# A change to a kernel

A Trainium2 kernel in raw Bass. Each change is traced through the code before it is run; then its result is given, and at the end why.

## The inputs

From the reference program:

~~~python
kernel_name = 'mk_macaron_d1_jaxref_r4_7d0880'
~~~

The reference program's inputs, by name, type and shape:

~~~text
L0_attn_x: float32 [2, 2048, 256]
L0_attn_norm1_scale: float32 [256]
L0_attn_norm2_scale: float32 [256]
L0_attn_Wq: float32 [256, 256]
L0_attn_bq: float32 [256]
L0_attn_Wk: float32 [256, 256]
L0_attn_bk: float32 [256]
L0_attn_Wv: float32 [256, 256]
L0_attn_bv: float32 [256]
L0_attn_Wg: float32 [256, 256]
L0_attn_bg: float32 [256]
L0_attn_Wo: float32 [256, 256]
L0_attn_bo: float32 [256]
L0_attn_router_W: float32 [256, 8]
L0_attn_router_b: float32 [8]
L0_attn_W1: float32 [8, 256, 1024]
L0_attn_b1: float32 [8, 1024]
L0_attn_W2: float32 [8, 1024, 256]
L0_attn_b2: float32 [8, 256]
L0_ffn_gate_w: float32 [16, 256]
L0_ffn_up_w: float32 [16, 1024, 256]
L0_ffn_up_b: float32 [16, 1024]
L0_ffn_gw: float32 [16, 1024, 256]
L0_ffn_gb: float32 [16, 1024]
L0_ffn_down_w: float32 [16, 256, 1024]
L0_ffn_down_b: float32 [16, 256]
L0_ffn_sh_gate_w: float32 [512, 256]
L0_ffn_sh_up_w: float32 [512, 256]
L0_ffn_sh_down_w: float32 [256, 512]
~~~

## The kernel

This version passes the check below. Parts that the changes do not touch are left out, as marked.

~~~python
from contextlib import ExitStack
import numpy as np
import concourse.bass as bass
from concourse import mybir
P = 128
ALU = mybir.AluOpType
ACT = mybir.ActivationFunctionType
AX = mybir.AxisListType
# ... lines 9 to 14 stand in the diff
BATCH, SEQ, D = 2, 2048, 256
N = BATCH * SEQ
T = N // P
K = D // P
EPS = 1e-5
FFN_E, FFN_F, FFN_CAP, SHARED_F = 16, 1024, N // 16 * 2, 512
MOE_E, MOE_F, MOE_CAP = 8, 1024, int(1.25 * (8 * 1024 / 8))
HEADS, DK, CHUNK = 16, 16, 64
HALF = P // DK
# ... lines 24 to 30 stand in the diff
C_RESET = C_SLOTHI + 16
C_ROW = C_RESET + T
C_MASK = C_ROW + 1
C_ALL = C_MASK + P + HALF
class Scope(ExitStack):
# ... lines 36 to 39 left out
    def sb(self, name, shape, dt=F32):
        return self.enter_context(self.nc.sbuf_tensor(f"{self.tag}_{name}", shape, dt))
    def ps(self, name, shape=(P, 512), dt=F32):
        return self.enter_context(self.nc.psum_tensor(f"{self.tag}_{name}", list(shape), dt))
    def sem(self, name):
        self.sems.append(self.nc.alloc_semaphore(name=f"{self.tag}_{name}"))
        return self.sems[-1]
# ... lines 47 to 50 left out
class Chain:
    def __init__(self, eng, sem):
        self.eng, self.sem, self.base, self.n = eng, sem, 0, 0
    def at(self, base):
        self.base, self.n = base, 0
    def step(self, ins, apart=False):
        ins.then_inc(self.sem, 1)
        self.n += 1
        if apart:
            wait_apart(self.eng, self.sem, self.base + self.n)
        else:
            self.eng.wait_ge(self.sem, self.base + self.n)
def wait_apart(eng, sem, value):
    eng.wait_ge(sem, value)
    eng.nop(nofuse=True)
# ... lines 66 to 76 left out
        for lag, step in stages:
# ... lines 78 to 87 left out
def norm_and_score(nc, tag, x_in, gate_w, consts, h_rows, x_all, ht_hi, ht_lo, logits, w_dram, w_hi, w_lo):
    E = gate_w.shape[2]
    with Scope(nc, tag) as s:
        ident = s.sb("ident", [P, P])
        gate = s.sb("gate", [P, K, E])
# ... lines 93 to 98 left out
        PIECE = raw.shape[1] // G
# ... lines 100 to 103 left out
        const_in, x_in_s = s.sem("const_in"), [s.sem(f"x_in{b}") for b in range(2)]
# ... lines 105 to 109 left out
        dve_own, pool_own, half_done = s.sem("dve_own"), s.sem("pool_own"), s.sem("half_done")
        block = s.enter_context(nc.Block())
        def group(arr, q, u):
            return arr[:, ds((q * 2 + u) * GT, GT), :]
        def tile(arr, q, u, t):
            return arr[:, ds((q * 2 + u) * GT + t, 1), :].rearrange("p t d -> p (t d)")
# ... lines 116 to 122 stand in the diff
            sp.dma_start(gate[:], gate_w).then_inc(const_in, 16)
            def load(q, u):
                sp.wait_ge(stat_done, q * 2 + (u + 1))
                sp.dma_start(group(x_all, q, u), rows_of(x_in, q, u)).then_inc(x_in_s[u], 16)
            def store(q, u):
                sp.wait_ge(h_done, q * 2 + (u + 3))
                sp.dma_start(rows_of(h_rows, q, u), h[:, u]).then_inc(h_out[u], 16)
            pipelined(sp, G, [(0, load), (1, store)])
            for u in range(2):
                sp.wait_ge(h_out[u], 16 * (G // 2) + 16)
        @block.gpsimd
        def _(pool):
            pool.memset(neg_half[:], -0.5).then_inc(half_done, 1)
            pool.wait_ge(half_done, 1)
            def root(q, u):
                g = q * 2 + u
                wait_apart(pool, stat_done, g + 3)
                wait_apart(pool, h_done, g + 1)
                pool.tensor_scalar(var_eps[:, u], mv[:, u, :, 1], EPS, None, ALU.add).then_inc(pool_own, 1)
                pool.wait_ge(pool_own, g + 1)
                pool.tensor_tensor(rstd[:, u], var_eps[:, u], neg_half[:], ALU.pow).then_inc(rstd_done, 1)
            def weights_low_part(q, u):
                wait_apart(pool, w_hi_done, 1)
                at = ds((q * 2 + u) * PIECE, PIECE)
                pool.tensor_tensor(w_lo[:].rearrange("p f w -> p (f w)")[:, at], raw[:, at],
                                   as_f32(w_hi[:].rearrange("p f w -> p (f w)")[:, at]), ALU.subtract
                                   ).then_inc(w_lo_done, 1)
            pipelined(pool, G, [(0, root), (3, weights_low_part)])
            pool.wait_ge(w_lo_done, G)
        @block.tensor
        def _(pe):
            pe.wait_ge(const_in, 32)
            def turn(q, u):
                g = q * 2 + u
                pe.wait_ge(h_done, g + 3)
                pe.wait_ge(hi_done, g + 1)
                for k in range(K):
                    for t in range(GT):
                        ins = pe.transpose(turned[u][:, k, t * P:(t + 1) * P], h[:, u, t, k * P:(k + 1) * P], ident[:])
                ins.then_inc(turn_done, 1)
            def score(q, u):
                g = q * 2 + u
                pe.wait_ge(ht_done, g + 1)
                pe.wait_ge(logit_done, g + 1)
                for t in range(GT):
                    for k in range(K):
                        ins = pe.matmul(scored[u][:, t, :], ht[:, u, k, t * P:(t + 1) * P], gate[:, k, :],
                                        start=(k == 0), stop=(k == K - 1))
                ins.then_inc(score_done, 1)
            pipelined(pe, G, [(1, turn), (2, score)])
        @block.scalar
        def _(act):
            act.dma_start(raw[:].rearrange("p (f w) -> p f w", f=w_hi.shape[1]),
                          w_dram.rearrange("f p w -> p f w")).then_inc(w_in, 16)
            act.wait_ge(w_in, 16)
            act.copy(w_hi[:].rearrange("p f w -> p (f w)"), raw[:]).then_inc(w_hi_done, 1)
            def copy_turned(q, u):
                g = q * 2 + u
                act.wait_ge(turn_done, g + 3)
                act.wait_ge(score_done, g + 1)
                act.wait_ge(lo_done, g + 1)
                for k in range(K):
                    ins = act.copy(ht[:, u, k, :], turned[u][:, k, :])
                ins.then_inc(ht_done, 1)
                for k in range(K):
                    ins = act.copy(ht_hi[:, k, columns(q, u)], turned[u][:, k, :])
                ins.then_inc(hi_done, 1)
            pipelined(act, G, [(1, copy_turned)])
        @block.vector
        def _(dve):
# ... lines 193 to 231 left out
def shared_and_search(nc, tag, w_hi, w_lo, x_all, ht_hi, ht_lo, logits, low, high, acc_out):
    E = FFN_E
    F_T = SHARED_F // P
    with Scope(nc, tag) as s:
        ones = s.sb("ones", [P, P], BF16)
        at_least = s.sb("at_least", [P, E, T], BF16)
        twice = s.sb("twice", [P, E, T])
        part = s.sb("part", [P, E])
# ... lines 240 to 259 left out
        dve_own = s.sem("dve_own")
        block = s.enter_context(nc.Block())
# ... lines 262 to 268 left out
        def _(sp):
            with sp.Fori(0, G // 2) as i:
                for b in range(2):
                    g = i * 2 + b
                    sp.wait_ge(out_done, g + 2)
                    sp.dma_start(acc_out[ds(g * (GT * P), GT * P), :].rearrange("(t p) d -> p t d", p=P),
                                 out[:, b]).then_inc(out_stored[b], 16)
            for b in range(2):
                sp.wait_ge(out_stored[b], 16 * (G // 2) + 16)
        @block.gpsimd
        def _(pool):
            pool.wait_ge(ends_done, 1)
            pool.partition_all_reduce(ends_all[:].rearrange("p a e -> p (a e)"),
                                      ends[:].rearrange("p a e -> p (a e)"), P,
                                      bass.bass_isa.ReduceOp.max).then_inc(ends_all_done, 1)
            def low_part(n, f):
                pool.wait_ge(act_hi_done, n + 1)
                pool.tensor_tensor(act_lo[:, f % 2], act_f[:, f % 2], as_f32(act_hi[:, f % 2]),
                                   ALU.subtract).then_inc(act_done, 1)
            with pool.Fori(0, G) as g:
                for f in range(F_T):
                    low_part(g * F_T + f, f)
        @block.tensor
        def _(pe):
            pe.wait_ge(ones_done, 1)
            def down(g, n, f):
# ... lines 295 to 297 left out
                for t in range(GT):
                    last = product(pe, ps_down[:, t, :],
# ... lines 300 to 303 left out
            def into(g, f):
                pe.wait_ge(act_done, g * F_T + (f + 1))
                for j, ps in enumerate((ps_gate, ps_up)):
                    for k in range(K):
                        w0 = (j * K + k) * P
                        last = product(pe, ps[f % 2][:], [w[:, f, w0:w0 + P] for w in (w_hi, w_lo)],
# ... lines 310 to 329 left out
        def _(act):
            with act.Fori(0, G // 2) as i:
                for b in range(2):
                    for f in range(F_T):
                        n = (i * 2 + b) * F_T + f
                        act.wait_ge(gu_done, n + 1)
                        act.wait_ge(act_done, n + 1)
                        act.activation(silu[:, f % 2], ps_gate[f % 2][:], ACT.Silu).then_inc(silu_done, 1)
        @block.vector
        def _(dve):
# ... lines 340 to 345 left out
            dve.memset(ones[:], 1.0).then_inc(ones_done, 1)
# ... lines 347 to 349 left out
            dve.tensor_scalar(ends[:, 1], ends[:, 1], -1.0, None, ALU.mult).then_inc(ends_done, 1)
# ... lines 351 to 356 left out
            def compare():
# ... lines 358 to 361 left out
                dve.tensor_copy(part_b[:], part[:]).then_inc(part_done, 1)
# ... lines 363 to 381 left out
            def one(g, b, last):
# ... lines 383 to 392 left out
                for t in range(0, GT, 2):
                    ins = dve.scalar_tensor_tensor(out[:, b, t:t + 2], ps_down[:, t:t + 2, :], 0.5,
                                                   x_all[:, ds(g * GT + t, 2), :], ALU.mult, ALU.add)
                ins.then_inc(out_done, 1)
                if not last:
# ... lines 398 to 407 stand in the diff
    else:
        best, best_i = largest
# ... lines 410 to 477 stand in the diff
            for r in range(ROUNDS):
                flat = sel_b[:, r].rearrange("p e t -> p (e t)")
                pe.wait_ge(sel_done, r + 1)
# ... lines 481 to 507 stand in the diff
                dve.wait_ge(prefix_done, r + 1)
                own.step(dve.tensor_copy(part[:], ps_total[r][:]))
                own.step(dve.tensor_tensor_scan(summed[:].rearrange("p e t -> p (e t)"),
                                                reset[:].rearrange("p e t -> p (e t)"),
                                                part[:].rearrange("p e t -> p (e t)"), 0.0, ALU.mult, ALU.add))
                own.step(dve.tensor_tensor(before[:], summed[:], part[:], ALU.subtract))
                own.step(dve.tensor_tensor(before[:], ps_before[r][:], before[:], ALU.add))
            if expert_chooses:
                own.step(dve.tensor_tensor(sel[:], logits[:], high[:].unsqueeze(2).to_broadcast(by_expert), ALU.is_ge))
                ask(0, sel)
# ... lines 518 to 523 stand in the diff
                left = counts[:].unsqueeze(2).to_broadcast(by_expert)
                own.step(dve.tensor_tensor(part[:], tie_pos[:], left, ALU.is_lt))
                own.step(dve.tensor_tensor(tie[:], tie[:], part[:], ALU.mult))
                own.step(dve.tensor_tensor(sel[:], sel[:], tie[:], ALU.add))
                own.step(dve.tensor_tensor(part[:], tie_pos[:], left, ALU.min))
                own.step(dve.tensor_tensor(pos[:], pos[:], part[:], ALU.add))
# ... lines 530 to 535 stand in the diff
                                               best_f[:, c, :].unsqueeze(1).to_broadcast(by_expert), ALU.is_equal))
                own.step(dve.tensor_tensor(sel[:], gate[:], tie[:], ALU.add))
                ask(0, sel)
                dve.wait_ge(gate_ready, 1)
                own.step(dve.tensor_scalar(share[:, 1], ratio[:], 1.0, None, ALU.add))
                own.step(dve.reciprocal(share[:, 0], share[:, 1]))
                own.step(dve.tensor_tensor(share[:, 1], share[:, 0], ratio[:], ALU.mult))
# ... lines 543 to 594 stand in the diff
    S = F_T * C
    IN = (2 if gated else 1)
    W = IN * K * P + D
    NI = NT // 2
    NMISC = 2 if gated else 1
    ITEM_AT = {4: 0, 6: 1} if gated else {13: 0, 15: 1, 17: 2, 19: 3, 21: 4}
# ... lines 601 to 603 left out
    A_RING = 4
    assert len(ITEM_AT) == NI and S % A_RING == 0 and F_T % RAW_RING == 0 and NI % NMISC == 0
    with Scope(nc, tag) as s:
        ident = s.sb("ident", [P, P])
        raw = s.sb("raw", [P, RAW_RING, W])
# ... lines 609 to 615 stand in the diff
        act_f = s.sb("act_f", [P, 2, 512])
        act_hi, act_lo = s.sb("act_hi", [P, A_RING, 512], F32R), s.sb("act_lo", [P, A_RING, 512], F32R)
        out = s.sb("out", [P, 2, NT, D])
        gcol = s.sb("gcol", [P, 2, NT])
# ... lines 620 to 623 left out
        const_in = s.sem("const_in")
# ... lines 625 to 627 left out
        rows_in, turned, xt_done = s.sem("rows_in"), s.sem("turned"), s.sem("xt_done")
        in_done, silu_done, act_done, down_done = (s.sem(n) for n in ("in_done", "silu_done", "act_done", "down_done"))
        read_out, out_done, scattered = s.sem("read_out"), s.sem("out_done"), s.sem("scattered")
        landed, gates_set = s.sem("landed"), s.sem("gates_set")
        dve_own, pool_own = s.sem("dve_own"), s.sem("pool_own")
        block = s.enter_context(nc.Block())
# ... lines 634 to 641 left out
        def _(sp):
            sp.dma_start(ident[:], consts[:, C_IDENT:C_IDENT + P]).then_inc(const_in, 16)
            def one(e, b, left):
                sp.wait_ge(out_done, e + 1)
                sp.dma_start(bias[:, b], bias_dram[ds(e, 1)].rearrange("e p c -> (e p) c")).then_inc(bias_in[b], 16)
                sp.dma_start(db[:, b], down_bias[ds(e, 1)].to_broadcast([P, D])).then_inc(bias_in[b], 16)
                for f in range(F_T):
                    sp.wait_ge(raw_hi, e * F_T + (f + 1))
                    sp.wait_ge(raw_lo, e * F_T + (f + 1))
                    sp.dma_start(raw[:, f % RAW_RING], w_dram[ds(e * F_T + f, 1)].rearrange("s p w -> (s p) w")
                                 ).then_inc(raw_in[f % RAW_RING], 16)
            experts(sp, one)
        @block.gpsimd
        def _(pool):
            own = Chain(pool, pool_own)
            PER = 2
            def gather(e):
                own.step(pool.tensor_copy(gid[:], gather_ids[:, ds(e, 1), :].rearrange("p e j -> p (e j)")), apart=True)
                for j in range(NT):
                    pool.indirect_dma_start(out=rows[:, j, :], out_offset=None, in_=h_rows,
# ... lines 662 to 667 stand in the diff
            gather(0)
            gather_after(0)
            def one(e, b, left):
# ... lines 671 to 679 left out
                pool.wait_ge(scattered, e * (16 * NT) + 16 * NT)
# ... lines 681 to 683 left out
        def _(pe):
            pe.wait_ge(const_in, 16)
            def turn(e, i):
                if i == 0:
                    pe.wait_ge(rows_in, e * (16 * NT) + 16 * NT)
                pe.wait_ge(xt_done, e * NI + (i + 1))
                for k in range(K):
                    for t in range(2):
                        last = pe.transpose(ps_turn[i % NMISC][:, k, t * P:(t + 1) * P],
                                            rows[:, 2 * i + t, k * P:(k + 1) * P], ident[:])
                last.then_inc(turned, 1)
            def down(e, st):
# ... lines 696 to 699 left out
                for t in range(t0, t1):
                    at = slice((t - t0) * P, (t - t0 + 1) * P)
                    last = product(pe, ps_down[:, t, :], [a[:, st % A_RING, at] for a in (act_hi, act_lo)],
                                   [w[:, f, IN * K * P:] for w in (w_hi, w_lo)],
                                   f == 0 and t % 2 == 0, f == F_T - 1)
                last.then_inc(down_done, 1)
            def into(e, st, b):
# ... lines 707 to 712 left out
                for j in range(IN):
                    for k in range(K):
                        w0 = (j * K + k) * P
                        last = product(pe, ps_in[st % 2][j][:, 0:(t1 - t0) * P],
# ... lines 717 to 719 left out
                last.then_inc(in_done, 1)
# ... lines 721 to 736 left out
        def _(act):
# ... lines 738 to 742 left out
            def hidden(e, st, b):
# ... lines 744 to 749 left out
                dst, func = (silu, ACT.Silu) if gated else (act_f, ACT.Gelu)
# ... lines 751 to 788 left out
        def _(dve):
# ... lines 790 to 798 left out
            def split_rows(e, i, b):
                dve.wait_ge(turned, e * NI + (i + 1))
                at = slice(2 * i * P, (2 * i + 2) * P)
                own.step(dve.tensor_copy(xt_hi[:, b, :, at], ps_turn[i % NMISC][:]))
                dve.tensor_tensor(xt_lo[:, b, :, at], ps_turn[i % NMISC][:], as_f32(xt_hi[:, b, :, at]),
                                  ALU.subtract).then_inc(xt_done, 1)
            def low_part(e, f):
                n = e * F_T + f
                dve.wait_ge(raw_hi, n + (RAW0 + 1))
                dve.tensor_tensor(w_lo[:, f], raw[:, f % RAW_RING], as_f32(w_hi[:, f]), ALU.subtract).then_inc(raw_lo, 1)
# ... lines 809 to 815 left out
            def activate(e, st, b):
# ... lines 817 to 824 left out
                if gated:
                    own.step(dve.scalar_tensor_tensor(act_n, ps_in[st % 2][1][:, 0:n],
                                                      bias[:, b, F_T + f:F_T + f + 1], silu[:, st % 2, 0:n],
                                                      ALU.add, ALU.mult))
# ... lines 829 to 835 stand in the diff
                dve.wait_ge(read_out, e * C + (c + 1 + READ0))
                for j in range(*CH[c]):
                    ins = dve.scalar_tensor_tensor(out[:, b, j, :], db[:, b], gcol[:, b, j:j + 1], out[:, b, j, :],
                                                   ALU.mult, ALU.add)
                if st == S - 1:
                    ins.then_inc(out_done, 1)
# ... lines 842 to 847 stand in the diff
                activate(0, st, 0)
                next_slice(0, st, 1)
            first = own.n
# ... lines 851 to 863 stand in the diff
                        activate(e + 1, st, 1 - b)
                        next_slice(e + 1, st, left - 1)
                    if S - LAG + st >= S - C:
                        add_bias(e, S - LAG + st, b)
# ... lines 868 to 880 stand in the diff
            w_hi, w_lo = (s2.sb(n, [P, SHARED_F // P, 2 * K * P + D], F32R) for n in ("w_hi", "w_lo"))
# ... lines 882 to 889 stand in the diff
    HW = P + HALF
    with Scope(nc, tag) as s:
        ident, mask = s.sb("ident", [P, P]), s.sb("mask", [P, HW])
# ... lines 893 to 916 left out
        const_in, w_hi_done, w_lo_done, set_up = (s.sem(n) for n in ("const_in", "w_hi_done", "w_lo_done", "set_up"))
# ... lines 918 to 931 left out
        block = s.enter_context(nc.Block())
        N_CONST = 8
        def row(arr, q, u):
# ... lines 935 to 938 left out
        def _(sp):
            def load(q, u):
                sp.wait_ge(a_done, q * 2 + (u + 1))
                sp.dma_start(row(x_all, q, u), rows_of(x_in, q, u)).then_inc(x_in_s[u], 16)
            def store(q, u):
                sp.wait_ge(total_done, q * 2 + (u + 1))
                sp.dma_start(rows_of(acc, q, u), row(x_all, q, u)).then_inc(stored[u], 16)
            pipelined(sp, T, [(10, store), (0, load)])
            for u in range(2):
                sp.wait_ge(stored[u], 16 * Q)
        @block.gpsimd
        def _(pool):
# ... lines 951 to 970 left out
            def rotate(q, u):
# ... lines 972 to 976 left out
                dst = rot_b[:, u].rearrange("p (h c j) -> p h c j", c=2, j=DK // 2)
# ... lines 978 to 988 left out
        def _(pe):
            pe.wait_ge(w_lo_done, K)
            pe.wait_ge(set_up, 1)
            for u in range(2):
                pe.matmul(ps_state[u][:].rearrange("p k c -> p (k c)"), zeros[:, 0:P], zeros[:], start=True, stop=False,
                          skip_group_check=True)
# ... lines 995 to 1010 left out
            def add_chunk(c, u):
                at = slice(c * CHUNK, (c + 1) * CHUNK)
# ... lines 1013 to 1029 left out
            def numerators(q, u):
# ... lines 1031 to 1034 left out
                for c in range(2):
                    at = slice(c * CHUNK, (c + 1) * CHUNK)
                    for k in range(2):
                        ins = pe.matmul(ps_num[at, k, :], qt[:, u, k, at], state[:, u, c, k, :], start=(k == 0), stop=True,
                                        skip_group_check=True)
# ... lines 1040 to 1055 left out
        def _(act):
# ... lines 1057 to 1100 left out
        def _(dve):
# ... lines 1102 to 1130 left out
            def add_bias(q, u):
# ... lines 1132 to 1138 left out
                dve.tensor_tensor(rot_a[:, u].rearrange("p (h c) -> p h c", c=DK),
                                  qk[:, u].rearrange("p (h c) -> p h c", c=DK),
                                  rope[:, ds(q, 1), 0:2, :].rearrange("p q c j -> p q (c j)")
                                  .to_broadcast([P, 2 * HEADS, DK]), ALU.mult).then_inc(rot_a_done, 1)
            def feature(q, u):
                dve.wait_ge(er_done, q * 2 + (u + 3))
                dve.wait_ge(s1_done, q * 2 + (u + 1))
                dve.scalar_tensor_tensor(phi[:, u], er[:, u], 1.0, pos_part[:, u], ALU.min, ALU.add).then_inc(phi_done, 1)
# ... lines 1147 to 1156 left out
            def divide(q, u):
# ... lines 1158 to 1170 left out
                dve.tensor_tensor(o[:, u].rearrange("p (k c) -> p k c", k=2), ps_num[:, :, 0:P],
                                  div[:].rearrange("p (k c) -> p k c", k=2), ALU.mult).then_inc(o_done, 1)
            def add_out(q, u):
# ... lines 1174 to 1176 left out
                dve.tensor_tensor(row(x2_all, q, u), ps_o[:, 1, :], row(x2_all, q, u), ALU.add).then_inc(x2_done, 1)
            pipelined(dve, T, [(10, add_out), (4, add_bias), (2, split_low), (6, state0), (7, state1), (5, feature),
                               (1, norm), (8, divide), (0, stat)])
def route(nc, tag, w, consts, x2_all, sums, h_rows, best, best_i, spare):
    with Scope(nc, tag) as s:
# ... lines 1182 to 1186 left out
        logits, top = s.sb("logits", [P, 2, 2, MOE_E]), s.sb("top", [P, 2, 2, 8])
# ... lines 1188 to 1191 left out
        const_in, mean_done, root_done, h_done, turn_done, ht_done, score_done, logit_done = (
            s.sem(n) for n in ("const_in", "mean_done", "root_done", "h_done", "turn_done", "ht_done", "score_done",
                               "logit_done"))
        h_out = [s.sem(f"h_out{b}") for b in range(2)]
        pool_own, zeros_done, spare_out = s.sem("pool_own"), s.sem("zeros_done"), s.sem("spare_out")
        best_done, index_done, kept = s.sem("best_done"), s.sem("index_done"), s.sem("kept")
        block = s.enter_context(nc.Block())
        R = T // 2
        @block.sync
        def _(sp):
            for dst, src in ((ident[:], consts[:, C_IDENT:C_IDENT + P]), (router[:], w["router"]),
                             (scale[:], w["norm2"].to_broadcast([P, D])), (rb[:], w["router_b"].to_broadcast([P, MOE_E]))):
# ... lines 1204 to 1210 stand in the diff
                sp.wait_ge(h_out[b], 16 * (R // 2) + 16)
        @block.gpsimd
        def _(pool):
            pool.memset(zeros[:], 0.0).then_inc(zeros_done, 1)
            pool.memset(neg_half[:], -0.5).then_inc(pool_own, 1)
            pool.wait_ge(pool_own, 1)
            pool.wait_ge(mean_done, 1)
            for r in range(R):
                at = slice(2 * r, 2 * r + 2)
                pool.tensor_tensor(root[:, at], root[:, at], neg_half[:, at], ALU.pow).then_inc(root_done, 1)
        @block.tensor
        def _(pe):
            pe.wait_ge(const_in, 64)
# ... lines 1224 to 1242 left out
        def _(act):
            act.wait_ge(zeros_done, 1)
            act.dma_start(spare.rearrange("(t p) d -> p t d", p=P),
                          zeros[:].unsqueeze(1).to_broadcast([P, MOE_CAP // P, D])).then_inc(spare_out, 16)
            def copy_turned(q, u):
                r = q * 2 + u
                act.wait_ge(turn_done, r + 3)
                act.wait_ge(score_done, r + 1)
                act.copy(ht[:, u], turned[u][:]).then_inc(ht_done, 1)
            pipelined(act, R, [(0, copy_turned)])
            act.wait_ge(spare_out, 16)
        @block.vector
        def _(dve):
            for sem, free in ((h_done, 2), (ht_done, 2), (logit_done, 2), (score_done, 2), (turn_done, 2), (h_out[0], 16), (h_out[1], 16)):
                dve.sem_inc(sem, free)
            dve.tensor_scalar(root[:], sums[:], 1.0 / D, None, ALU.mult).then_inc(mean_done, 1)
            dve.wait_ge(const_in, 64)
            def norm(q, u):
# ... lines 1261 to 1264 left out
                for t in range(2):
                    at = ds(r * 2 + t, 1)
# ... lines 1267 to 1269 left out
            def keep_logits(q, u):
                r = q * 2 + u
                dve.wait_ge(score_done, r + 3)
                dve.tensor_tensor(logits[:, u], scored[u][:],
                                  rb[:].unsqueeze(1).to_broadcast([P, 2, MOE_E]), ALU.add).then_inc(logit_done, 1)
            def largest(q, u):
# ... lines 1276 to 1285 left out
                dve.tensor_copy(best[:, ds(r * 2, 2), :], top[:, u])
                dve.tensor_copy(best_i[:, ds(r * 2, 2), :], top_i[:, u]).then_inc(kept, 1)
                dve.wait_ge(kept, r + 1)
            pipelined(dve, R, [(0, norm), (3, largest), (2, keep_logits)])
# ... lines 1290 to 1307 stand in the diff
    ffn_w = (w["gate_w"], w["shared_w"], w["ffn_w"], w["ffn_b"], w["ffn_db"], w["consts"])
    ffn(nc, "f1", w["x"], acc1, *ffn_w)
    attention_and_moe(nc, "m", acc1, acc2, w, w["consts"])
    ffn(nc, "f2", acc2, out, *ffn_w)
# ... lines 1312 to 1333 left out
def hidden_slices(ins, down):
    E, F = down.shape[:2]
# ... lines 1336 to 1345 left out
    o["ffn_b"] = np.ascontiguousarray(np.concatenate([by_tile(a["ffn_gb"]), by_tile(a["ffn_up_b"])], axis=2))
# ... lines 1347 to 1368 left out
~~~

## The check

Each version is built for the chip and then run in the instruction-level simulator with its race detector on. The run must end, and the outputs must be finite and agree with the reference within bounds. A version can fail by a data race, a semaphore race, a deadlock, NaN or inf, wrong values, a read of memory that it has not written, or a refusal by the build. The simulator fills memory that was never written with NaN and refuses most reads of bytes that still belong to an earlier tile.

## Change 1, to the kernel above

~~~diff
--- before.py
+++ after.py
@@ -9,6 +9,7 @@
 F32 = mybir.dt.float32
 F32R = mybir.dt.float32r
 BF16 = mybir.dt.bfloat16
+F16 = mybir.dt.float16
 I32 = mybir.dt.int32
 U32 = mybir.dt.uint32
 ds = bass.ds
@@ -24,7 +25,6 @@
 GT = 4
 G = T // GT
 W_RING = 4
-IDC = 5
 C_IDENT, C_TRI, C_IOTA = 0, P, 2 * P
 C_TILE = 3 * P
 C_SLOTHI = C_TILE + T
@@ -116,7 +116,7 @@
         def columns(q, u):
             return ds((q * 2 + u) * (GT * P), GT * P)
         def rows_of(dram, q, u):
-            return dram[columns(q, u), :].rearrange("(t p) d -> p t d", p=P)
+            return dram[columns(q, u), 0:D].rearrange("(t p) d -> p t d", p=P)
         @block.sync
         def _(sp):
             sp.dma_start(ident[:], consts[:, C_IDENT:C_IDENT + P]).then_inc(const_in, 16)
@@ -398,10 +398,13 @@
                     halve((g + 1) * F_T)
                     compare()
             groups(dve, one)
-def make_lists(nc, tag, E, NT, consts, logits, bracket, largest, gather_ids, scatter_ids, gate_cols):
-    HB = 8
-    NB = T // HB
-    HOTS = 8
+def make_lists(nc, tag, E, NT, consts, logits, bracket, largest, h_rows, gather_ids, scatter_ids):
+    EG = E // 4
+    X = EG * T
+    LANES = 32
+    R = NT * 4
+    PARTS = 2 if E > 8 else 1
+    XP = X // PARTS
     expert_chooses = bracket is not None
     if expert_chooses:
         low, high = bracket
@@ -410,68 +413,47 @@
     with Scope(nc, tag) as s:
         cst = s.sb("cst", [P, C_ALL])
         tri, ones = (s.sb(n, [P, P], BF16) for n in ("tri", "ones"))
-        lanes = s.sb("lanes", [P, P, HB], BF16)
-        reset, sel, tie, gate, summed, pos, row, tie_pos, part = (
-            s.sb(n, [P, E, T]) for n in ("reset", "sel", "tie", "gate", "summed", "pos", "row", "tie_pos", "part"))
-        sel_b, lane_b = s.sb("sel_b", [P, 2, E, T], BF16), s.sb("lane_b", [P, E, T], BF16)
-        pos_i, part_i = s.sb("pos_i", [P, E, T], I32), s.sb("part_i", [P, E, T], I32)
-        row_hot = s.sb("row_hot", [P, E, T, NT], BF16)
-        vals = s.sb("vals", [P, E, T, IDC], BF16)
-        moved = s.sb("moved", [P, E, T, NT * IDC], BF16)
-        hot = s.sb("hot", [P, HOTS, P, HB], BF16)
+        reset, sel, tie, summed, pos, tie_pos, part = (
+            s.sb(n, [P, E, T]) for n in ("reset", "sel", "tie", "summed", "pos", "tie_pos", "part"))
+        gate, shown = s.sb("gate", [P, E, T]), s.sb("shown", [P, T, E])
+        sel_b = s.sb("sel_b", [P, 2, E, T], BF16)
+        pos_i, lane_i, row_i = (s.sb(n, [P, E, T], I32) for n in ("pos_i", "lane_i", "row_i"))
+        lane, row = s.sb("lane", [P, 4, EG, T], F16), s.sb("row", [P, 4, EG, T], F16)
+        token_f, token = s.sb("token_f", [P, T]), s.sb("token", [P, T], F16)
+        row_hot = s.sb("row_hot", [P, R, 4, X], F16)
+        moved = s.sb("moved", [P, R, 4, X], F16)
+        hot = s.sb("hot", [P, 4, LANES, X], F16)
         counts = s.sb("counts", [P, E])
-        slots = s.sb("slots", [P, E, NT, IDC])
-        idf, tmp = s.sb("idf", [P, E, NT]), s.sb("tmp", [P, E, NT])
         if not expert_chooses:
+            idf, tmp = s.sb("idf", [P, E, NT]), s.sb("tmp", [P, E, NT])
             slot_no = s.sb("slot_no", [P, E, NT])
             best_f = s.sb("best_f", [P, 2, T])
             ratio, share = s.sb("ratio", [P, T]), s.sb("share", [P, 2, T])
         ROUNDS = 2 if expert_chooses else 1
         ps_before = [s.ps(f"before{r}", (P, E, T)) for r in range(ROUNDS)]
         ps_total = [s.ps(f"total{r}", (P, E, T)) for r in range(ROUNDS)]
-        PER_BANK = 512 // (NT * IDC)
-        n_banks = -(-E // PER_BANK)
-        ps_slots = [s.ps(f"slots{i}", (P, PER_BANK, NT * IDC)) for i in range(n_banks)]
+        ps_slots = s.ps("slots", (P, EG, R, 4))
         const_in, const_done = s.sem("const_in"), s.sem("const_done")
-        sel_done, prefix_done, row_done = s.sem("sel_done"), s.sem("prefix_done"), s.sem("row_done")
-        hot_done, hot_used = s.sem("hot_done"), s.sem("hot_used")
-        pool_moved, dve_moved, row_hot_done = s.sem("pool_moved"), s.sem("dve_moved"), s.sem("row_hot_done")
-        gate_asked, gate_ready, gate_made = s.sem("gate_asked"), s.sem("gate_ready"), s.sem("gate_made")
-        vals_done, dve_own, pool_own = s.sem("vals_done"), s.sem("dve_own"), s.sem("pool_own")
+        sel_done, prefix_done = s.sem("sel_done"), s.sem("prefix_done")
+        hot_done, moved_done, slots_done = s.sem("hot_done"), s.sem("moved_done"), s.sem("slots_done")
+        gate_asked, gate_ready = s.sem("gate_asked"), s.sem("gate_ready")
+        gate_shown, gate_stored = s.sem("gate_shown"), s.sem("gate_stored")
+        dve_own = s.sem("dve_own")
         block = s.enter_context(nc.Block())
         by_expert = [P, E, T]
-        def by_dve(e):
-            return NT > 4 and e % 2 == 1
-        def move(eng, e):
-            return eng.tensor_tensor(moved[:, e].rearrange("p t (j c) -> p t j c", c=IDC),
-                                     vals[:, e].unsqueeze(2).to_broadcast([P, T, NT, IDC]),
-                                     row_hot[:, e].unsqueeze(3).to_broadcast([P, T, NT, IDC]), ALU.mult)
         @block.sync
         def _(sp):
             sp.dma_start(cst[:], consts).then_inc(const_in, 16)
+            sp.wait_ge(gate_shown, 1)
+            sp.dma_start(h_rows[:, D:D + E].rearrange("(t p) e -> p t e", p=P), shown[:]).then_inc(gate_stored, 16)
+            sp.wait_ge(gate_stored, 16)
         @block.scalar
         def _(act):
             if expert_chooses:
-                act.activation(gate[:], logits[:], ACT.Sigmoid).then_inc(gate_ready, 1)
+                act.activation(shown[:].rearrange("p t e -> p e t"), logits[:], ACT.Sigmoid).then_inc(gate_shown, 1)
             else:
                 act.wait_ge(gate_asked, 1)
                 act.activation(ratio[:], ratio[:], ACT.Exp).then_inc(gate_ready, 1)
-        @block.gpsimd
-        def _(pool):
-            own = Chain(pool, pool_own)
-            pool.wait_ge(const_in, 16)
-            own.step(pool.tensor_copy(vals[:, :, :, 0], cst[:, C_TILE:C_TILE + T].unsqueeze(1).to_broadcast(by_expert)))
-            own.step(pool.tensor_copy(vals[:, :, :, 1], cst[:, C_ROW:C_ROW + 1].unsqueeze(2).to_broadcast(by_expert)))
-            pool.wait_ge(gate_ready if expert_chooses else gate_made, 1)
-            for c in range(2):
-                own.step(pool.tensor_copy(vals[:, :, :, 2 + c], gate[:]))
-                own.step(pool.tensor_tensor(gate[:], gate[:], vals[:, :, :, 2 + c], ALU.subtract))
-            pool.tensor_copy(vals[:, :, :, 4], gate[:]).then_inc(vals_done, 1)
-            pool.wait_ge(vals_done, 1)
-            pool.wait_ge(row_hot_done, 1)
-            for e in range(E):
-                if not by_dve(e):
-                    move(pool, e).then_inc(pool_moved, 1)
         @block.tensor
         def _(pe):
             pe.wait_ge(const_done, 1)
@@ -481,27 +463,26 @@
                 pe.matmul(ps_before[r][:].rearrange("p e t -> p (e t)"), tri[:], flat, start=True, stop=True)
                 pe.matmul(ps_total[r][:].rearrange("p e t -> p (e t)"), ones[:], flat,
                           start=True, stop=True).then_inc(prefix_done, 1)
-            for e in range(E):
-                made = sum(by_dve(i) == by_dve(e) for i in range(e + 1))
-                pe.wait_ge(dve_moved if by_dve(e) else pool_moved, made)
-                for n in range(NB):
-                    m = e * NB + n
-                    pe.wait_ge(hot_done, m + 1)
-                    for t in range(HB):
-                        last = pe.matmul(ps_slots[e // PER_BANK][:, e % PER_BANK, :], hot[:, m % HOTS, :, t],
-                                         moved[:, e, n * HB + t, :], start=(n == 0 and t == 0),
-                                         stop=(n == NB - 1 and t == HB - 1))
-                    last.then_inc(hot_used, 1)
+            for n in range(PARTS):
+                pe.wait_ge(moved_done, n + 1)
+                pe.wait_ge(hot_done, n + 1)
+                for x in range(n * XP, (n + 1) * XP):
+                    ins = pe.matmul(ps_slots[:, x // T], hot[:, :, :, x].rearrange("p f l -> p (f l)"),
+                                    moved[:, :, :, x], start=(x == 0), stop=(x % T == T - 1), skip_group_check=True)
+            ins.then_inc(slots_done, 1)
         @block.vector
         def _(dve):
             own = Chain(dve, dve_own)
-            dve.wait_ge(const_in, 16)
-            dve.tensor_copy(tri[:], cst[:, C_TRI:C_TRI + P])
-            dve.memset(ones[:], 1.0)
-            dve.tensor_copy(lanes[:], cst[:, C_IOTA:C_IOTA + P].unsqueeze(2).to_broadcast([P, P, HB]))
-            dve.tensor_copy(reset[:], cst[:, C_RESET:C_RESET + T].unsqueeze(1).to_broadcast(by_expert)
-                            ).then_inc(const_done, 1)
-            dve.wait_ge(const_done, 1)
+            def set_up():
+                dve.wait_ge(const_in, 16)
+                dve.tensor_copy(tri[:], cst[:, C_TRI:C_TRI + P])
+                own.step(dve.tensor_scalar(token_f[:], cst[:, C_TILE:C_TILE + T], float(P), cst[:, C_ROW:C_ROW + 1],
+                                           ALU.mult, ALU.add))
+                dve.tensor_scalar(token[:], token_f[:], -float(N // 2), None, ALU.add)
+                dve.memset(ones[:], 1.0)
+                dve.tensor_copy(reset[:], cst[:, C_RESET:C_RESET + T].unsqueeze(1).to_broadcast(by_expert)
+                                ).then_inc(const_done, 1)
+                dve.wait_ge(const_done, 1)
             def ask(r, chosen):
                 dve.tensor_copy(sel_b[:, r], chosen[:]).then_inc(sel_done, 1)
             def prefix(r, before):
@@ -518,6 +499,7 @@
                 own.step(dve.tensor_tensor(tie[:], logits[:], low[:].unsqueeze(2).to_broadcast(by_expert), ALU.is_ge))
                 own.step(dve.tensor_tensor(tie[:], tie[:], sel[:], ALU.subtract))
                 ask(1, tie)
+                set_up()
                 prefix(0, pos)
                 own.step(dve.tensor_scalar(counts[:], summed[:, :, T - 1], -1.0, float(FFN_CAP), ALU.mult, ALU.add))
                 prefix(1, tie_pos)
@@ -530,6 +512,7 @@
             else:
                 dve.tensor_tensor(ratio[:], best[:, :, 1], best[:, :, 0], ALU.subtract).then_inc(gate_asked, 1)
                 own.step(dve.tensor_copy(best_f[:], best_i[:, :, 0:2].rearrange("p t c -> p c t")))
+                set_up()
                 expert_no = cst[:, C_SLOTHI:C_SLOTHI + E].unsqueeze(2).to_broadcast(by_expert)
                 for c, hot_c in enumerate((gate, tie)):
                     own.step(dve.tensor_tensor(hot_c[:], expert_no,
@@ -543,52 +526,52 @@
                 for c, hot_c in enumerate((gate, tie)):
                     own.step(dve.tensor_tensor(hot_c[:], hot_c[:],
                                                share[:, c, :].unsqueeze(1).to_broadcast(by_expert), ALU.mult))
-                dve.tensor_tensor(gate[:], gate[:], tie[:], ALU.add).then_inc(gate_made, 1)
+                dve.tensor_tensor(shown[:].rearrange("p t e -> p e t"), gate[:], tie[:], ALU.add).then_inc(gate_shown, 1)
                 prefix(0, pos)
                 own.step(dve.scalar_tensor_tensor(sel[:], pos[:], float(MOE_CAP) - 0.5, sel[:], ALU.is_lt, ALU.mult))
                 own.step(dve.tensor_scalar(counts[:], summed[:, :, T - 1], float(MOE_CAP), None, ALU.min))
             own.step(dve.scalar_tensor_tensor(pos[:], pos[:], 1.0, sel[:], ALU.add, ALU.mult))
             own.step(dve.tensor_scalar(pos_i[:], pos[:], -1.0, None, ALU.add))
-            own.step(dve.tensor_scalar(part_i[:], pos_i[:], P.bit_length() - 1, None, ALU.arith_shift_right))
-            dve.tensor_copy(row[:], part_i[:]).then_inc(row_done, 1)
-            dve.wait_ge(row_done, 1)
-            for j in range(NT):
-                ins = dve.tensor_scalar(row_hot[:, :, :, j], row[:], float(j), None, ALU.is_equal)
-            ins.then_inc(row_hot_done, 1)
-            own.step(dve.tensor_scalar(part_i[:], pos_i[:], P - 1, None, ALU.bitwise_and))
-            own.step(dve.tensor_copy(lane_b[:], part_i[:]))
-            for e in range(E):
-                for n in range(NB):
-                    m = e * NB + n
-                    if m >= HOTS:
-                        dve.wait_ge(hot_used, m - HOTS + 1)
-                    dve.tensor_tensor(hot[:, m % HOTS], lanes[:],
-                                      lane_b[:, e, n * HB:(n + 1) * HB].unsqueeze(1).to_broadcast([P, P, HB]),
-                                      ALU.is_equal).then_inc(hot_done, 1)
-                if e + 1 < E and by_dve(e + 1):
-                    dve.wait_ge(vals_done, 1)
-                    dve.wait_ge(row_hot_done, 1)
-                    move(dve, e + 1).then_inc(dve_moved, 1)
-            dve.wait_ge(hot_used, E * NB)
-            for i in range(n_banks):
-                e0, e1 = i * PER_BANK, min(E, (i + 1) * PER_BANK)
-                last = dve.tensor_copy(slots[:, e0:e1].rearrange("p e j c -> p e (j c)"), ps_slots[i][:, 0:e1 - e0])
-            own.step(last)
-            own.step(dve.scalar_tensor_tensor(idf[:], slots[:, :, :, 0], float(P), slots[:, :, :, 1], ALU.mult, ALU.add))
-            own.step(dve.tensor_copy(gather_ids[:], idf[:]))
-            own.step(dve.tensor_tensor(tmp[:], slots[:, :, :, 2], slots[:, :, :, 3], ALU.add))
-            own.step(dve.tensor_tensor(gate_cols[:], tmp[:], slots[:, :, :, 4], ALU.add))
-            if expert_chooses:
-                own.step(dve.tensor_scalar(gate_cols[:], gate_cols[:], 0.5, None, ALU.mult))
-            else:
+            own.step(dve.tensor_scalar(lane_i[:], pos_i[:], LANES - 1, None, ALU.bitwise_and))
+            own.step(dve.tensor_scalar(row_i[:], pos_i[:], LANES.bit_length() - 1, None, ALU.arith_shift_right))
+            own.step(dve.tensor_copy(row[:].rearrange("p f g t -> p g f t"), row_i[:].rearrange("p (g f) t -> p g f t", f=4)))
+            own.step(dve.tensor_copy(lane[:].rearrange("p f g t -> p g f t"), lane_i[:].rearrange("p (g f) t -> p g f t", f=4)))
+            row_x, lane_x = (a[:].rearrange("p f g t -> p f (g t)") for a in (row, lane))
+            for n in range(PARTS):
+                at = slice(n * XP, (n + 1) * XP)
+                for r in range(R):
+                    ins = dve.tensor_scalar(row_hot[:, r, :, at], row_x[:, :, at], float(r), None, ALU.is_equal)
+                own.step(ins)
+                for g in range(n * XP // T, (n + 1) * XP // T):
+                    tx = slice(g * T, (g + 1) * T)
+                    ins = dve.tensor_tensor(moved[:, :, :, tx].rearrange("p r f t -> p (r f) t"),
+                                            row_hot[:, :, :, tx].rearrange("p r f t -> p (r f) t"),
+                                            token[:].unsqueeze(1).to_broadcast([P, R * 4, T]), ALU.mult)
+                ins.then_inc(moved_done, 1)
+                for i in range(LANES):
+                    ins = dve.tensor_scalar(hot[:, :, i, at], lane_x[:, :, at], float(i), None, ALU.is_equal)
+                ins.then_inc(hot_done, 1)
+            dve.wait_ge(slots_done, 1)
+            def place(dst):
+                out = dst[:].rearrange("p (g f) j -> p g f j", f=4)
+                slots = ps_slots[:].rearrange("p g (j q) f -> p g j q f", q=4)
+                for f in range(4):
+                    for q in range(4):
+                        ins = dve.tensor_scalar(out[q * LANES:(q + 1) * LANES, :, f, :],
+                                                slots[f * LANES:(f + 1) * LANES, :, :, q, f],
+                                                float(N // 2), None, ALU.add)
+                return ins
+            own.step(place(gather_ids))
+            if not expert_chooses:
+                own.step(place(idf))
                 slot_tiles = cst[:, C_SLOTHI:C_SLOTHI + NT].unsqueeze(1).to_broadcast([P, E, NT])
                 own.step(dve.tensor_scalar(slot_no[:], slot_tiles, float(P), cst[:, C_ROW:C_ROW + 1], ALU.mult, ALU.add))
                 own.step(dve.tensor_tensor(tmp[:], slot_no[:], counts[:].unsqueeze(2).to_broadcast([P, E, NT]), ALU.is_ge))
-                own.step(dve.scalar_tensor_tensor(tmp[:], slot_no[:], float(N), tmp[:], ALU.add, ALU.mult))
+                own.step(dve.scalar_tensor_tensor(tmp[:], slot_no[:], float(N - N // 2), tmp[:], ALU.add, ALU.mult))
                 own.step(dve.tensor_tensor(idf[:], idf[:], tmp[:], ALU.add))
-            own.step(dve.tensor_copy(scatter_ids[:], idf[:]))
+                own.step(dve.tensor_copy(scatter_ids[:], idf[:]))
 def run_experts(nc, tag, E, NT, gated, w_dram, bias_dram, down_bias, consts, h_rows, acc,
-                gather_ids, scatter_ids, gate_cols):
+                gather_ids, scatter_ids):
     F_T = FFN_F // P
     CH = [(c, min(c + 4, NT)) for c in range(0, NT, 4)]
     C = len(CH)
@@ -609,7 +592,7 @@
         w_hi, w_lo = s.sb("w_hi", [P, F_T, W], F32R), s.sb("w_lo", [P, F_T, W], F32R)
         bias = s.sb("bias", [P, 2, IN * F_T])
         db = s.sb("db", [P, 2, D])
-        rows = s.sb("rows", [P, NT, D])
+        rows = s.sb("rows", [P, NT, D + E])
         xt_hi = s.sb("xt_hi", [P, 2, K, NT * P], F32R)
         xt_lo = s.sb("xt_lo", [P, 2, K, NT * P], F32R)
         silu = s.sb("silu", [P, 2, 512])
@@ -662,6 +645,7 @@
                                             in_offset=bass.IndirectOffsetOnAxis(ap=gid[:, j:j + 1], axis=0)
                                             ).then_inc(rows_in, 16)
             def gather_after(e):
+                pool.wait_ge(gates_set, e + 1)
                 pool.wait_ge(turned, e * NI + NI)
                 wait_apart(pool, rows_in, e * (16 * NT) + 16 * NT)
                 gather(e + 1)
@@ -829,7 +813,8 @@
                 own.step(dve.tensor_copy(hi_n, act_n))
                 dve.tensor_tensor(lo_n, act_n, as_f32(hi_n), ALU.subtract).then_inc(act_done, 1)
             def gates(e, b):
-                dve.tensor_copy(gcol[:, b], gate_cols[:, ds(e, 1), :].rearrange("p e j -> p (e j)")).then_inc(gates_set, 1)
+                dve.tensor_scalar(gcol[:, b], rows[:, :, ds(D + e, 1)].rearrange("p j c -> p (j c)"),
+                                  0.5 if gated else 1.0, None, ALU.mult).then_inc(gates_set, 1)
             def add_bias(e, st, b):
                 c = st % C
                 dve.wait_ge(gates_set, e + 1)
@@ -842,6 +827,8 @@
             low_part(0, 0)
             for i in range(NI):
                 split_rows(0, i, 0)
+            dve.wait_ge(rows_in, 16 * NT)
+            gates(0, 0)
             for f in range(1, AHEAD):
                 low_part(0, f)
             for st in range(LAG):
@@ -851,13 +838,14 @@
             PER = NI + S * (2 if gated else 1)
             def one(e, b, left):
                 own.at(e * PER + first)
-                gates(e, b)
                 for st in range(LAG, S):
                     activate(e, st, b)
                     if st - LAG >= S - C:
                         add_bias(e, st - LAG, b)
                     if st in ITEM_AT and left:
                         split_rows(e + 1, ITEM_AT[st], 1 - b)
+                        if ITEM_AT[st] == 0:
+                            gates(e + 1, 1 - b)
                     next_slice(e, st, left)
                 for st in range(LAG):
                     if left:
@@ -868,13 +856,11 @@
             experts(dve, one)
 def ffn(nc, tag, x_in, acc, gate_w, shared_w, ffn_w, ffn_b, ffn_db, consts):
     NT = FFN_CAP // P
-    h_rows = nc.dram_tensor(f"{tag}_h", (N, D), F32, kind="Internal").ap()
+    h_rows = nc.dram_tensor(f"{tag}_h", (N, D + FFN_E), F32, kind="Internal").ap()
     with Scope(nc, tag) as s:
         logits = s.sb("logits", [P, FFN_E, T])
         low, high = s.sb("low", [P, FFN_E]), s.sb("high", [P, FFN_E])
         ids = s.sb("ids", [P, FFN_E, NT], U32)
-        ids2 = s.sb("ids2", [P, FFN_E, NT], U32)
-        gates = s.sb("gates", [P, FFN_E, NT])
         with Scope(nc, tag) as s2:
             x_all = s2.sb("x_all", [P, T, D])
             ht_hi, ht_lo = s2.sb("ht_hi", [P, K, N], F32R), s2.sb("ht_lo", [P, K, N], F32R)
@@ -882,8 +868,8 @@
             norm_and_score(nc, tag + "n", x_in, gate_w, consts, h_rows, x_all, ht_hi, ht_lo, logits, shared_w, w_hi,
                            w_lo)
             shared_and_search(nc, tag + "s", w_hi, w_lo, x_all, ht_hi, ht_lo, logits, low, high, acc)
-        make_lists(nc, tag + "l", FFN_E, NT, consts, logits, (low, high), None, ids, ids2, gates)
-        run_experts(nc, tag + "e", FFN_E, NT, True, ffn_w, ffn_b, ffn_db, consts, h_rows, acc, ids, ids2, gates)
+        make_lists(nc, tag + "l", FFN_E, NT, consts, logits, (low, high), None, h_rows, ids, ids)
+        run_experts(nc, tag + "e", FFN_E, NT, True, ffn_w, ffn_b, ffn_db, consts, h_rows, acc, ids, ids)
 def attention(nc, tag, x_in, acc, w, consts, x2_all, sums):
     Q = T // BATCH
     QK, VG = slice(0, 2 * D), slice(2 * D, 4 * D)
@@ -1204,7 +1190,7 @@
                 sp.dma_start(dst, src).then_inc(const_in, 16)
             def store(q, u):
                 sp.wait_ge(h_done, q * 2 + (u + 3))
-                sp.dma_start(h_rows[ds((q * 2 + u) * (2 * P), 2 * P), :].rearrange("(t p) d -> p t d", p=P), h[:, u]
+                sp.dma_start(h_rows[ds((q * 2 + u) * (2 * P), 2 * P), 0:D].rearrange("(t p) d -> p t d", p=P), h[:, u]
                              ).then_inc(h_out[u], 16)
             pipelined(sp, R, [(0, store)])
             for b in range(2):
@@ -1290,18 +1276,17 @@
             dve.wait_ge(logit_done, R + 2)
 def attention_and_moe(nc, tag, x_in, acc, w, consts):
     NT = MOE_CAP // P
-    h_rows = nc.dram_tensor(f"{tag}_h", (N, D), F32, kind="Internal").ap()
+    h_rows = nc.dram_tensor(f"{tag}_h", (N, D + MOE_E), F32, kind="Internal").ap()
     with Scope(nc, tag) as s:
         best, best_i = s.sb("best", [P, T, 8]), s.sb("best_i", [P, T, 8], U32)
         ids, ids2 = s.sb("ids", [P, MOE_E, NT], U32), s.sb("ids2", [P, MOE_E, NT], U32)
-        gates = s.sb("gates", [P, MOE_E, NT])
         with Scope(nc, tag) as s2:
             x2_all, sums = s2.sb("x2_all", [P, T, D]), s2.sb("sums", [P, T])
             attention(nc, tag + "a", x_in, acc, w, consts, x2_all, sums)
             route(nc, tag + "r", w, consts, x2_all, sums, h_rows, best, best_i, acc[N:N + MOE_CAP])
-        make_lists(nc, tag + "l", MOE_E, NT, consts, None, None, (best, best_i), ids, ids2, gates)
+        make_lists(nc, tag + "l", MOE_E, NT, consts, None, None, (best, best_i), h_rows, ids, ids2)
         run_experts(nc, tag + "e", MOE_E, NT, False, w["moe_w"], w["moe_b"], w["moe_db"], consts, h_rows, acc,
-                    ids, ids2, gates)
+                    ids, ids2)
 def macaron(nc, w, out):
     acc1 = nc.dram_tensor("after_ffn1", (N, D), F32, kind="Internal").ap()
     acc2 = nc.dram_tensor("after_moe", (N + MOE_CAP, D), F32, kind="Internal").ap()
~~~

### Trace

1. The diff, hunk by hunk.
- `F16` is added and `IDC` is removed.
- `rows_of` in the norm stage takes columns `0:D`; `store` in `route` does the same.
- `make_lists` buffers: fp16 `lane`, `row`, `token`, `row_hot`, `moved`, `hot`; a new `shown`; one PSUM tensor `ps_slots`.
- `make_lists` engines: the Pool block goes; SP gains a store of `shown` into `h_rows[:, D:D+E]`; ACT writes `shown`; PE has a new slot loop; DVE has `set_up`, the part loop and `place`.
- `run_experts`: `rows` becomes `[P, NT, D + E]`; `gather_after` waits on `gates_set`; `gates` reads `rows` and moves earlier.
- `ffn` and `attention_and_moe`: `h_rows` widens; `gates` goes, and in `ffn` also `ids2`, with `ids` passed twice.

2. Shapes. FFN: `FFN_CAP` = 4096//16*2 = 512, NT = 4, EG = 4, X = 4*32 = 128, R = 16, PARTS = 2, XP = 64. MoE: `MOE_CAP` = 1280, NT = 10, EG = 2, X = 64, R = 40, PARTS = 1. `ps_slots` per partition is 4*16*4 = 256 fp32 for FFN and 2*40*4 = 320 for MoE, each under the 512 of one bank. FFN uses four prefix banks plus this one, five of eight.

3. SBUF. FFN lists: `hot` 32768 B, `row_hot` and `moved` 16384 B each, about 30 KiB of 2 KiB arrays, `cst` 601*4 = 2404 B; near 100 KiB, far below 208 KiB. In `run_experts`, `rows` grows by 4*16*4 = 256 B (FFN) while `gates` and `ids2` free 256 B each outside. For MoE it grows by 10*8*4 = 320 B and `gates` frees 8*10*4 = 320 B. The expert stage is no tighter in payload bytes.

4. Is fp16 exact? `token` = tile*128 + row − 2048, so −2048..2047; every integer to 2048 in magnitude is representable in fp16. `row` is −1..39 and `lane` 0..31. Each product is by 0 or 1, and PSUM accumulates fp32 with at most one nonzero term per slot, so ids are exact. An unselected token has `pos_i` = −1: lane 31, row −1, which matches no `float(r)`, so it adds 0.

5. PSUM accumulation. `start=(x == 0)` is set once; the output covers 128 partitions (f, l). By the Trainium skill on PSUM, that clears the bits of the whole bank on all four quadrants. x = 0..31 fill `ps_slots[:, 0]`. At x = 32, `ps_slots[:, 1]` still has clear bits and is overwritten; x = 33 adds. The columns of the groups are disjoint, so no partial sum is lost. The last x (127 or 63) carries `slots_done`, and PE completes in order.

6. Do `hot` and `moved` pair up? Output partition (f, l), column (r, f'): the useful entries have f = f'. `place` reads `slots[f*32:(f+1)*32, :, :, q, f]`, exactly the diagonal, and r = 4j + q. Position = 32r + l = 128j + 32q + l, which lands on partition 32q + l, column j. Expert e = 4g + f agrees with both `"p (g f) t"` splits. Input and output start at multiples of 32 with 32 partitions, and there is one PSUM tensor input, so no two SBUF inputs differ in quadrant. The output is 4-byte SBUF.

7. Can DVE overwrite what PE reads in part 1? Part 0 writes x 0..63; `moved_done` and `hot_done` reach 1. Part 1 writes x 64..127 in `row_hot`, `moved`, `hot`; PE at n = 0 reads x < 64 only. Bytes are disjoint, and the n = 1 reads wait for 2. `row_hot` is read back only after `own.step(ins)`. No slot is reused, so the removed `dve.wait_ge(hot_used, m - HOTS + 1)` guards nothing any more.

8. `set_up`. `tri`, `token`, `ones`, `reset` precede `const_done`, which DVE itself awaits and PE awaits before using `tri`. `token_f` is closed by `own.step` before `token` reads it. FFN calls it after `ask(1, tie)` and before `prefix(0, pos)`; PE waits `const_done` first, then `sel_done`, and DVE does not wait for PE before `set_up`, so there is no cycle. In MoE it precedes the read of `cst` by `expert_no`.

9. `shown`. FFN: ACT writes every (t, e) by Sigmoid, then `gate_shown`. MoE: DVE writes it from `gate` and `tie`, both behind `own.step`. SP waits `gate_shown`, stores, and waits `gate_stored` 16. The first D columns were stored in earlier blocks, so all D + E columns of all N rows are written before any gather. The row order `(t p)` matches token = 128t + p.

10. Unfilled MoE slots. `ps_slots` gives 0 there, so the gather id is 2048, a valid row, and the gate is now that token's own gate instead of 0. Does this corrupt a real row? `tmp` = slot_no + 4096 − 2048, and adding `idf` = 2048 gives 4096 + slot_no ≤ 5375, inside the N + 1280 rows. The junk goes to spare rows, which `rows_of` in the second FFN never reads. FFN's selection adds ties up to `FFN_CAP`, so all 512 slots are full, which makes `ids` serve both uses.

11. `gates(0, 0)` follows `dve.wait_ge(rows_in, 16 * NT)`. Could a later gather also feed that count? `gather_after(0)` waits `gates_set` ≥ 1, which follows this read, so no. For e + 1, `split_rows(e + 1, 0, ...)` waits `turned` ≥ (e+1)*NI + 1; PE's `turn` at i = 0 had waited for all 16*NT of that expert. So `rows` has landed, and its overwrite by gather e + 2 needs `gates_set` ≥ e + 2.

12. Does the new Pool wait close a cycle? `gather_after(e)` already waits for the last `turned` of e. `gates(e + 1)` comes right after item 0 (st = 4 or 13), and NI items are spaced after it. DVE up to that point needs activations of e and the rows of e + 1, gathered one expert earlier (expert 1 before the loop). Pool's body lines in `one` are left out; the printed order shows no cycle. The three waits before `gid`'s copy still end in `wait_apart`.

13. `gcol` reuse. `gates(e + 1, 1 - b)` writes the half last used by e − 1. Every `add_bias(e - 1, ...)` ran on DVE by the tail of the previous trip, and each waited `read_out` for its chunk, so whoever fills `out` before it is finished with e − 1. The `own.step` waits in `activate`, between those reads and `gates(e + 1, 1 - b)`, cover DVE's own reads. ACT's exact reads of `gcol` are left out, but that count bounds them. The chain count `PER` = NI + S*(2 or 1) is unaffected, because `gates` steps `gates_set` and not `own`.

14. Scale. FFN's old 0.5 on `gate_cols` is now `0.5 if gated else 1.0`; MoE keeps 1.0. `ds(D + e, 1)` puts an int on the left of the loop expression; whether that builds is not shown, though ordinary expression arithmetic would accept it. The column index 256 + e stays inside D + E.

15. Weighing. No fault emerged. The riskiest new access is DVE's read of the gate column in `rows` beside the next gather; `pool.wait_ge(gates_set, e + 1)` closes it on one side and the `turned` wait on the other. The remaining doubt lies in left-out Pool and ACT lines and builder details. The forecast is a pass.

Verdict before the run: it passes the check (chance of passing: 80 in 100).

### Result

The version passed the check. It also gave the right result on a Trainium2 chip.

## Why change 1 passed

A near version produced NaN or inf:

~~~text
NonfiniteError: m_h has 1024 nan elements, 2.941176470588235% of the runs that the gather moves
~~~

From that version to this one:

~~~diff
--- before.py
+++ after.py
@@ -26,5 +26,4 @@
 G = T // GT
 W_RING = 4
-H_ROW = D + 16
 C_IDENT, C_TRI, C_IOTA = 0, P, 2 * P
 C_TILE = 3 * P
@@ -594,5 +593,5 @@
         bias = s.sb("bias", [P, 2, IN * F_T])
         db = s.sb("db", [P, 2, D])
-        rows = s.sb("rows", [P, NT, H_ROW])
+        rows = s.sb("rows", [P, NT, D + E])
         xt_hi = s.sb("xt_hi", [P, 2, K, NT * P], F32R)
         xt_lo = s.sb("xt_lo", [P, 2, K, NT * P], F32R)
@@ -858,5 +857,5 @@
 def ffn(nc, tag, x_in, acc, gate_w, shared_w, ffn_w, ffn_b, ffn_db, consts):
     NT = FFN_CAP // P
-    h_rows = nc.dram_tensor(f"{tag}_h", (N, H_ROW), F32, kind="Internal").ap()
+    h_rows = nc.dram_tensor(f"{tag}_h", (N, D + FFN_E), F32, kind="Internal").ap()
     with Scope(nc, tag) as s:
         logits = s.sb("logits", [P, FFN_E, T])
@@ -1278,5 +1277,5 @@
 def attention_and_moe(nc, tag, x_in, acc, w, consts):
     NT = MOE_CAP // P
-    h_rows = nc.dram_tensor(f"{tag}_h", (N, H_ROW), F32, kind="Internal").ap()
+    h_rows = nc.dram_tensor(f"{tag}_h", (N, D + MOE_E), F32, kind="Internal").ap()
     with Scope(nc, tag) as s:
         best, best_i = s.sb("best", [P, T, 8]), s.sb("best_i", [P, T, 8], U32)
~~~

The change lets the gather move E gate columns beside each token row, so the place to break is the row's width: every element of a gathered row must have been written.

The norm and route stages now store only `0:D`. `make_lists` adds `h_rows[:, D:D + E]` from `shown`, which ACT or DVE fills completely before `gate_shown`, and SP waits for `gate_stored`. Since `h_rows` is declared `(N, D + FFN_E)` and `(N, D + MOE_E)`, and `rows` is `[P, NT, D + E]`, the two stores tile each row exactly.

The near version used one width, `H_ROW = D + 16` = 272. For the FFN that equals `D + FFN_E`, so nothing was missing. For the MoE the stores covered 256 + 8 = 264 columns and left 8 unwritten. A gather of 128 rows moves 128*272 = 34816 elements, of which 128*8 = 1024 are NaN: 2.941176470588235%, the figures reported for `m_h`.

The printed `gates` code reads only columns D to D + E − 1; the message objects to what the gather moves. The deciding rule, that a moved element must have been written, comes from the message and the check's NaN fill. This version also ran correctly on the chip; no chip run of the near version is shown.

The trace in hindsight. The forecast was right. Step 9 decided it: "all D + E columns of all N rows are written before any gather". Step 15 ranked another access as riskiest, the gate read beside the next gather.

Step 12 is false in "NI items are spaced after it": item 0 is itself one of the NI, so NI − 1 follow, 1 for the FFN and 4 for the MoE.

Step 12 also leaned on left-out Pool lines, step 13 on left-out lines for who signals `read_out`, and step 14 guessed that `ds(D + e, 1)` builds. The pass settles that it builds and that these runs met no deadlock.

To carry over. When a gathered row is widened to carry extra columns, add up the widths that the stores write for each caller and compare them with the declared row width, because a shared constant can fit one caller and leave unwritten columns in another.
